# A change to a kernel

A Trainium2 kernel in Tile for eight cores. Each change is traced through the code before it is run; then its result is given, and at the end why.

## The inputs

From the reference program:

~~~python
kernel_name = 'mk_conv_seq_d1_conv_nchw512_r2_c1aab3'
_drawn_inputs = setup_float32
def setup_float32(seed: int=0):
    np.random.seed(seed)
    _w = jnp.asarray
    def _rec_inputs():
        import jax
        import jax.numpy as jnp
        _gk = jax.random.key(0)
        x = 7.22e-05 + 1 * jax.random.normal(jax.random.fold_in(_gk, 1), (4, 256, 32, 32), jnp.float32)
        return x
    x = _rec_inputs()
    def _L0_conv_setup():
        import jax, jax.numpy as jnp
        import numpy as np
        C = 256
        CQK = C // 8
        key = jax.random.key(0)
        ks = jax.random.split(key, 7)
        s = 0.02
        x = jax.random.normal(ks[0], (4, C, 32, 32), dtype=jnp.float32)
        Wq = jax.random.normal(ks[1], (CQK, C), dtype=jnp.float32) * s
        bq = jnp.zeros((CQK,), dtype=jnp.float32)
        Wk = jax.random.normal(ks[2], (CQK, C), dtype=jnp.float32) * s
        bk = jnp.zeros((CQK,), dtype=jnp.float32)
        Wv = jax.random.normal(ks[3], (C, C), dtype=jnp.float32) * s
        bv = jnp.zeros((C,), dtype=jnp.float32)
        return {'x': x, 'Wq': Wq, 'bq': bq, 'Wk': Wk, 'bk': bk, 'Wv': Wv, 'bv': bv}
    _L0_conv_all = _L0_conv_setup()
    _L0_conv_in = {k: v for k, v in _L0_conv_all.items() if k in ('Wq', 'bq', 'Wk', 'bk', 'Wv', 'bv')}
    del _L0_conv_all
    return {'x': x, 'L0_conv_Wq': _L0_conv_in['Wq'], 'L0_conv_bq': _L0_conv_in['bq'], 'L0_conv_Wk': _L0_conv_in['Wk'], 'L0_conv_bk': _L0_conv_in['bk'], 'L0_conv_Wv': _L0_conv_in['Wv'], 'L0_conv_bv': _L0_conv_in['bv']}
def setup_float32(seed=0):
    import zlib
    import numpy as np
    out = dict(_drawn_inputs(seed))
    spreads = {'L0_conv_bq': (0.0, 0.8), 'L0_conv_bk': (0.0, 0.8), 'L0_conv_bv': (0.0, 0.1)}
    factors = {'L0_conv_Wq': 4.268, 'L0_conv_Wk': 4.042, 'L0_conv_Wv': 3.241}
    for name, (base, spread) in spreads.items():
        noise = np.random.default_rng([zlib.crc32(name.encode()), seed]).standard_normal(out[name].shape)
        drawn = base * np.exp(spread * noise) if base else spread * noise
        out[name] = jnp.asarray(drawn.astype(out[name].dtype))
    for name, factor in factors.items():
        out[name] = (out[name] * factor).astype(out[name].dtype)
    return out
def setup_inputs():
    return {k: jnp.asarray(v).astype(jnp.bfloat16) for k, v in setup_float32(0).items()}
~~~

## The kernel

This version passes the check below.

~~~python
import concourse.bass as bass
from concourse import mybir
from concourse.libnrt import (
    PhysicalAddress,
    get_dma_mask_from_physical,
    logical_to_physical_core_id,
)
from concourse.masks import make_identity
P = 128
BF = mybir.dt.bfloat16
F32 = mybir.dt.float32
ACT = mybir.ActivationFunctionType
ALU = mybir.AluOpType
AX = mybir.AxisListType
ENG = mybir.EngineType
NT = 4
VW = 130
def input_shard_spec():
    return {
        "x": (("core_a", "core_b"), None, None, None),
        "L0_conv_Wv": ("hbm", None),
    }
def kernel(tc, ins, outs):
    nc = tc.nc
    x = ins["x"].rearrange("b (k p) h w -> p (b k) (h w)", p=P)
    out = outs[0].rearrange("b (k p) h w -> p (b k) (h w)", p=P).rearrange(
        "p a (t j) -> p a t j", t=NT
    )
    wq, wk, wv = ins["L0_conv_Wq"], ins["L0_conv_Wk"], ins["L0_conv_Wv"]
    bq, bk, bv = ins["L0_conv_bq"], ins["L0_conv_bk"], ins["L0_conv_bv"]
    def place(arm):
        rank = arm.logical % 8
        base = arm.logical - rank
        phys = [
            logical_to_physical_core_id(base + r, arm.node_id_4, trn_type="TRN2")
            for r in range(8)
        ]
        return rank, phys
    with (
        tc.sbuf_pool(name="sb", bufs=1) as sb,
        tc.sbuf_pool(name="wk", bufs=2) as wkp,
        tc.psum_pool(name="ps", bufs=1) as psp,
    ):
        x_sb = sb.tile([P, 2, 1024], BF, name="x_sb")
        wqk_sb = sb.tile([64, 256], BF, name="wqk_sb")
        wv_sb = sb.tile([P, 256], BF, name="wv_sb")
        bq_sb = sb.tile([32, 1], BF, name="bq_sb")
        bk_sb = sb.tile([P, 1], BF, name="bk_sb")
        bv_sb = sb.tile([P, 2], BF, name="bv_sb")
        bv32 = sb.tile([P, 2], F32, name="bv32")
        xb = sb.tile([P, 2, NT, P], F32, name="xb")
        own = [sb.tile([P, 2, 2, P], BF, name=f"own{i}") for i in range(NT)]
        recv = sb.tile([P, NT, 3, 2, 2, P], BF, name="recv")
        ident = sb.tile([P, P], BF, name="ident")
        warm = sb.tile([P, 512], BF, name="warm")
        wT = [sb.tile([P, P], BF, name=f"wT{k}") for k in range(2)]
        wvT = sb.tile([P, 2, P], BF, name="wvT")
        vT = sb.tile([P, 2, 8, VW], BF, name="vT")
        qd = sb.tile([P, NT, P], BF, name="qd")
        ka = sb.tile([P, 1024], BF, name="ka")
        junk = sb.tile([P, 512], BF, name="junk")
        with tc.collective(
            replica_groups=[list(range(8))],
            shared_outs=[recv[:], vT[:], *(t[:] for t in own)],
            sems=NT * 4 + 1,
        ) as cc:
            vsem = cc.sems[NT * 4]
            with tc.manual_schedule(
                engines={ENG.PE, ENG.Activation, ENG.DVE, ENG.SP, ENG.Pool}
            ):
                nc.sync.dma_start(out=x_sb[:, :, 0:512], in_=x[:, :, 0:512])
                nc.scalar.dma_start(out=wqk_sb[0:32, :], in_=wq[:, :])
                nc.sync.dma_start(out=wqk_sb[32:64, :], in_=wk[:, :])
                nc.sync.dma_start(out=x_sb[:, :, 512:1024], in_=x[:, :, 512:1024])
                nc.sync.dma_start(out=wv_sb[:], in_=wv[:, :])
                nc.vector.memset(warm[:], 0.0)
                nc.vector.memset(qd[0:96], 0.0)
                hv = nc.vector.partition_id() % 2
                ha = nc.scalar.partition_id() % 2
                tab = wkp.tile([P, 1], F32, name="tab")
                nc.scalar.activation(tab[:], warm[:, 0:1], ACT.Exp)
                make_identity(nc, ident[:])
                hg = nc.gpsimd.partition_id() % 2
                nc.gpsimd.dma_start(out=bk_sb[96:128, :], in_=bk[:].unsqueeze(1))
                nc.gpsimd.dma_start(out=bq_sb[:], in_=bq[:].unsqueeze(1))
                nc.gpsimd.dma_start(out=bv_sb[:], in_=bv[:].rearrange("(k p) -> p k", p=P))
                nc.gpsimd.memset(ka[0:96], -1.0)
                nc.gpsimd.memset(vT[:, 0, :, P:VW], 1.0)
                nc.gpsimd.tensor_copy(bv32[:], bv_sb[:])
                x_t = x_sb[:].rearrange("p k (t h i) -> p k t h i", t=NT, h=2)
                def residual(f, ch):
                    k = hg if ch == 0 else 1 - hg
                    nc.gpsimd.tensor_scalar(
                        xb[:, ch, 2 * f : 2 * f + 2, :],
                        x_t[:, bass.ds(k, 1), 2 * f : 2 * f + 2, bass.ds(hg, 1), :],
                        bv32[:, bass.ds(k, 1)],
                        None,
                        op0=ALU.add,
                    )
                def bank(i, shape, name, dt=F32):
                    return psp.tile(shape, dt, name=name, offset=2048 * i)
                pwm = bank(5, [P, 512], "pwm")
                for cols in (512, 512, 512, 512, 512, 256):
                    nc.tensor.matmul(
                        pwm[:, 0:cols], warm[:, 0:P], warm[:, 0:cols], start=True, stop=True
                    )
                pw = bank(1, [P, 2, 64], "pw", BF)
                for kc in range(2):
                    nc.tensor.transpose(
                        pw[:, kc, :], wqk_sb[:, kc * P : (kc + 1) * P], ident[0:64, 0:64]
                    )
                for kc in range(2):
                    nc.vector.tensor_copy(
                        wT[kc][:].rearrange("p (w g d) -> p w g d", w=2, g=2),
                        pw[:, kc, :]
                        .rearrange("p (w d) -> p w d", w=2)
                        .unsqueeze(2)
                        .to_broadcast([P, 2, 2, 32]),
                    )
                pqk = [bank(0, [P, 512], "pqk0"), bank(4, [P, 512], "pqk1")]
                def qk_mm(f):
                    for kc in range(2):
                        nc.tensor.matmul(
                            pqk[f][:],
                            wT[kc][:],
                            x_sb[:, kc, f * 512 : (f + 1) * 512],
                            start=kc == 0,
                            stop=kc == 1,
                        )
                def k_evac(f):
                    nc.scalar.activation(
                        ka[96:128, f * 512 : (f + 1) * 512],
                        pqk[f][96:128, :],
                        ACT.Identity,
                        bias=bk_sb[96:128, :],
                    )
                def q_cols(it, n, h):
                    f, t = it // 2, it % 2
                    src = pqk[f][0:32, :].rearrange("p (t h i) -> p t h i", t=2, h=2)[
                        :, t : t + n, bass.ds(h, 1), :
                    ]
                    return qd[96:128, it : it + n, :], src
                def s1_mm(it, h):
                    nc.tensor.matmul(
                        s1[it][:, h * 512 : (h + 1) * 512],
                        qd[:, it, :],
                        ka[:, h * 512 : (h + 1) * 512],
                        start=True,
                        stop=True,
                    )
                def v_proj(c):
                    pv = bank(6 + c, [P, 4, P], f"pv{c}")
                    for j in range(4):
                        jt = c * 4 + j
                        for kc in range(2):
                            nc.tensor.matmul(
                                pv[:, j, :],
                                x_sb[:, kc, jt * P : (jt + 1) * P],
                                wvT[:, kc, :],
                                start=kc == 0,
                                stop=kc == 1,
                            )
                    return pv
                def v_evac(c, pv):
                    nc.scalar.copy(vT[:, 0, c * 4 : (c + 1) * 4, 0:P], pv[:])
                row_max = {}
                s1, s2, e, acc, rec = {}, {}, {}, {}, {}
                def max_part(it, h):
                    src = s1[it][:, h * 512 : (h + 1) * 512]
                    if h == 0:
                        row_max[it] = wkp.tile([P, 2], F32, name="mh")
                        nc.vector.reduce_max(row_max[it][:, 0:1], src, axis=AX.X)
                    else:
                        nc.vector.tensor_scalar(
                            junk[:],
                            src,
                            row_max[it][:, 0:1],
                            None,
                            op0=ALU.max,
                            op1=ALU.max,
                            accum_out=row_max[it][:, 1:2],
                        )
                def full_max(it):
                    row_max[it] = wkp.tile([P, 2], F32, name="mh")
                    nc.vector.reduce_max(row_max[it][:, 1:2], s1[it][:], axis=AX.X)
                def make_diag(it):
                    m = row_max[it]
                    nc.vector.tensor_scalar(
                        qd[0:96, it, 0:96], ident[0:96, 0:96], m[0:96, 1:2], None, op0=ALU.mult
                    )
                    nc.vector.tensor_scalar(
                        qd[0:32, it, 96:128],
                        ident[96:128, 96:128],
                        m[96:128, 1:2],
                        None,
                        op0=ALU.mult,
                    )
                def sT_mm(it):
                    s2[it] = [bank(h, [P, 4, P], f"s2_{it}_{h}") for h in range(2)]
                    for jt in range(8):
                        nc.tensor.matmul(
                            s2[it][jt // 4][:, jt % 4, :],
                            ka[:, jt * P : (jt + 1) * P],
                            qd[:, it, :],
                            start=True,
                            stop=True,
                        )
                def exp(it, h):
                    if h == 0:
                        e[it] = wkp.tile([P, 8, P], BF, name="e")
                    nc.scalar.activation(e[it][:, h * 4 : (h + 1) * 4, :], s2[it][h][:], ACT.Exp)
                def av(it, ch):
                    if ch == 0:
                        acc[it] = [bank(2 + c, [P, 512], f"acc{it}_{c}") for c in range(2)]
                    n = P + 1 - ch
                    for jt in range(8):
                        nc.tensor.matmul(
                            acc[it][ch][:, 0:n],
                            e[it][:, jt, :],
                            vT[:, ch, jt, 0:n],
                            start=jt == 0,
                            stop=jt == 7,
                        )
                def recip(it):
                    rec[it] = wkp.tile([P, 1], F32, name="r")
                    nc.vector.reciprocal(rec[it][:], acc[it][0][:, P : P + 1])
                o = {}
                def scale(it, ch):
                    o[it, ch] = wkp.tile([P, P], BF, name=f"o{ch}")
                    nc.scalar.activation(
                        o[it, ch][:], acc[it][ch][:, 0:P], ACT.Copy, scale=rec[it][:]
                    )
                def pT(it, ch):
                    return acc[it][ch][:, 256:320].bitcast(BF)
                def out_t(it, ch):
                    nc.tensor.transpose(pT(it, ch), o[it, ch][:], ident[:])
                def finish(it, ch):
                    nc.vector.tensor_tensor(
                        own[it][:, ch, 0, :], pT(it, ch), xb[:, ch, it, :], op=ALU.add
                    )
                def add_bq(cols, eng):
                    dst, src = cols
                    if eng is nc.vector:
                        nc.vector.tensor_scalar(dst, src, bq_sb[:], None, op0=ALU.add)
                    else:
                        nc.scalar.activation(dst, src, ACT.Identity, bias=bq_sb[:])
                qk_mm(0)
                k_evac(0)
                pwv = bank(1, [P, 2, P], "pwv", BF)
                for kc in range(2):
                    nc.tensor.transpose(
                        pwv[:, kc, :], wv_sb[:, kc * P : (kc + 1) * P], ident[:]
                    )
                nc.vector.tensor_copy(wvT[:], pwv[:])
                qk_mm(1)
                add_bq(q_cols(0, 1, hv), nc.vector)
                add_bq(q_cols(1, 1, hv), nc.vector)
                k_evac(1)
                pv0 = v_proj(0)
                v_evac(0, pv0)
                s1[0] = bank(0, [P, 1024], "s1_0")
                s1_mm(0, 0)
                max_part(0, 0)
                residual(0, 0)
                residual(0, 1)
                pv1 = v_proj(1)
                add_bq(q_cols(2, 2, ha), nc.scalar)
                v_evac(1, pv1)
                s1_mm(0, 1)
                max_part(0, 1)
                s1[1] = bank(2, [P, 1024], "s1_1")
                s1_mm(1, 0)
                s1_mm(1, 1)
                s1[2] = bank(4, [P, 1024], "s1_2")
                s1_mm(2, 0)
                s1_mm(2, 1)
                for arm in tc.SwitchCoreId([ENG.Pool], n=256):
                    rank, phys = place(arm)
                    peer = rank ^ 1
                    pa = PhysicalAddress.from_phys(phys[peer])
                    mask = get_dma_mask_from_physical(phys[rank], phys[peer])
                    cc.remote_dma(
                        vT[:, 1].rearrange("p j c -> p (j c)"),
                        vT[:, 0].rearrange("p j c -> p (j c)"),
                        remote_sem=vsem,
                        pid=pa.pnc,
                        routing_id=pa.rid,
                        dma_engine_mask=mask,
                    )
                    cc.wait_inc(vsem, bin(mask).count("1"), acquire=[vT[:, 1]])
                residual(1, 0)
                residual(1, 1)
                make_diag(0)
                sT_mm(0)
                exp(0, 0)
                exp(0, 1)
                full_max(1)
                make_diag(1)
                s1[3] = bank(6, [P, 1024], "s1_3")
                s1_mm(3, 0)
                s1_mm(3, 1)
                av(0, 0)
                av(0, 1)
                sT_mm(1)
                max_part(2, 0)
                recip(0)
                scale(0, 0)
                scale(0, 1)
                exp(1, 0)
                exp(1, 1)
                max_part(2, 1)
                make_diag(2)
                out_t(0, 0)
                out_t(0, 1)
                finish(0, 0)
                finish(0, 1)
                sT_mm(2)
                av(1, 0)
                av(1, 1)
                max_part(3, 0)
                recip(1)
                scale(1, 0)
                scale(1, 1)
                exp(2, 0)
                exp(2, 1)
                max_part(3, 1)
                make_diag(3)
                out_t(1, 0)
                out_t(1, 1)
                finish(1, 0)
                finish(1, 1)
                sT_mm(3)
                av(2, 0)
                av(2, 1)
                recip(2)
                scale(2, 0)
                scale(2, 1)
                exp(3, 0)
                exp(3, 1)
                out_t(2, 0)
                out_t(2, 1)
                finish(2, 0)
                finish(2, 1)
                av(3, 0)
                av(3, 1)
                recip(3)
                scale(3, 0)
                scale(3, 1)
                out_t(3, 0)
                out_t(3, 1)
                finish(3, 0)
                finish(3, 1)
            for arm in tc.SwitchCoreId([ENG.Pool, ENG.SP], n=256):
                rank, phys = place(arm)
                masks = [get_dma_mask_from_physical(phys[r], phys[0]) for r in range(1, 8)]
                if rank == 0:
                    cc.wait_entry_barrier(synchronizes=[recv[:], *(t[:] for t in own)])
                    for it in range(NT):
                        for b in (0, 2, 1, 3):
                            src = own[it][:] if b == 0 else recv[:, it, b - 1]
                            n_in = 2 * sum(
                                bin(masks[r - 1]).count("1") for r in (2 * b, 2 * b + 1) if r
                            )
                            cc.wait_inc(cc.sems[it * 4 + b], n_in, acquire=[src])
                            nc.sync.dma_start(
                                out=out[:, 2 * b : 2 * b + 2, it],
                                in_=src.rearrange("p k h i -> p k (h i)"),
                            )
                else:
                    pa = PhysicalAddress.from_phys(phys[0])
                    for it in range(NT):
                        b, h = rank // 2, rank % 2
                        for ch in range(2):
                            k = ch ^ h
                            cc.remote_dma(
                                own[it][:, k, 1, :] if b == 0 else recv[:, it, b - 1, k, h, :],
                                own[it][:, ch, 0, :],
                                remote_sem=cc.sems[it * 4 + b],
                                pid=pa.pnc,
                                routing_id=pa.rid,
                                dma_engine_mask=masks[rank - 1],
                            )
~~~

## The check

Each version is built for the chip and then run in the instruction-level simulator with its race detector on. The run must end, and the outputs must be finite and agree with the reference within bounds. A version can fail by a data race, a semaphore race, a deadlock, NaN or inf, wrong values, a read of memory that it has not written, or a refusal by the build. The simulator fills memory that was never written with NaN and refuses most reads of bytes that still belong to an earlier tile. Tile gives a tile its slot at its first write; tiles of one tag take their slots in the order in which the code first writes them, while other ready work may be reordered; a deadlock over slots is found when the kernel is built.

## Change 1, to the kernel above

~~~diff
--- before.py
+++ after.py
@@ -79,11 +79,11 @@
                 ha = nc.scalar.partition_id() % 2
                 tab = wkp.tile([P, 1], F32, name="tab")
                 nc.scalar.activation(tab[:], warm[:, 0:1], ACT.Exp)
+                nc.gpsimd.dma_start(out=bk_sb[96:128, :], in_=bk[:].unsqueeze(1))
                 make_identity(nc, ident[:])
-                hg = nc.gpsimd.partition_id() % 2
-                nc.gpsimd.dma_start(out=bk_sb[96:128, :], in_=bk[:].unsqueeze(1))
                 nc.gpsimd.dma_start(out=bq_sb[:], in_=bq[:].unsqueeze(1))
                 nc.gpsimd.dma_start(out=bv_sb[:], in_=bv[:].rearrange("(k p) -> p k", p=P))
+                hg = nc.gpsimd.partition_id() % 2
                 nc.gpsimd.memset(ka[0:96], -1.0)
                 nc.gpsimd.memset(vT[:, 0, :, P:VW], 1.0)
                 nc.gpsimd.tensor_copy(bv32[:], bv_sb[:])
@@ -140,9 +140,13 @@
                         :, t : t + n, bass.ds(h, 1), :
                     ]
                     return qd[96:128, it : it + n, :], src
+                def s1_half(it, h):
+                    if isinstance(s1[it], list):
+                        return s1[it][h][:]
+                    return s1[it][:, h * 512 : (h + 1) * 512]
                 def s1_mm(it, h):
                     nc.tensor.matmul(
-                        s1[it][:, h * 512 : (h + 1) * 512],
+                        s1_half(it, h),
                         qd[:, it, :],
                         ka[:, h * 512 : (h + 1) * 512],
                         start=True,
@@ -166,7 +170,7 @@
                 row_max = {}
                 s1, s2, e, acc, rec = {}, {}, {}, {}, {}
                 def max_part(it, h):
-                    src = s1[it][:, h * 512 : (h + 1) * 512]
+                    src = s1_half(it, h)
                     if h == 0:
                         row_max[it] = wkp.tile([P, 2], F32, name="mh")
                         nc.vector.reduce_max(row_max[it][:, 0:1], src, axis=AX.X)
@@ -196,7 +200,7 @@
                         op0=ALU.mult,
                     )
                 def sT_mm(it):
-                    s2[it] = [bank(h, [P, 4, P], f"s2_{it}_{h}") for h in range(2)]
+                    s2[it] = [bank(h + (4 if it == 2 else 0), [P, 4, P], f"s2_{it}_{h}") for h in range(2)]
                     for jt in range(8):
                         nc.tensor.matmul(
                             s2[it][jt // 4][:, jt % 4, :],
@@ -253,21 +257,21 @@
                     )
                 nc.vector.tensor_copy(wvT[:], pwv[:])
                 qk_mm(1)
-                add_bq(q_cols(0, 1, hv), nc.vector)
-                add_bq(q_cols(1, 1, hv), nc.vector)
+                add_bq(q_cols(0, 2, hv), nc.vector)
                 k_evac(1)
                 pv0 = v_proj(0)
                 v_evac(0, pv0)
-                s1[0] = bank(0, [P, 1024], "s1_0")
+                add_bq(q_cols(2, 2, ha), nc.scalar)
+                s1[0] = [bank(h, [P, 512], f"s1_0_{h}") for h in range(2)]
                 s1_mm(0, 0)
                 max_part(0, 0)
+                s1_mm(0, 1)
+                max_part(0, 1)
                 residual(0, 0)
                 residual(0, 1)
+                residual(1, 0)
                 pv1 = v_proj(1)
-                add_bq(q_cols(2, 2, ha), nc.scalar)
                 v_evac(1, pv1)
-                s1_mm(0, 1)
-                max_part(0, 1)
                 s1[1] = bank(2, [P, 1024], "s1_1")
                 s1_mm(1, 0)
                 s1_mm(1, 1)
@@ -288,7 +292,6 @@
                         dma_engine_mask=mask,
                     )
                     cc.wait_inc(vsem, bin(mask).count("1"), acquire=[vT[:, 1]])
-                residual(1, 0)
                 residual(1, 1)
                 make_diag(0)
                 sT_mm(0)
@@ -301,11 +304,11 @@
                 s1_mm(3, 1)
                 av(0, 0)
                 av(0, 1)
-                sT_mm(1)
                 max_part(2, 0)
                 recip(0)
                 scale(0, 0)
                 scale(0, 1)
+                sT_mm(1)
                 exp(1, 0)
                 exp(1, 1)
                 max_part(2, 1)
@@ -315,35 +318,35 @@
                 finish(0, 0)
                 finish(0, 1)
                 sT_mm(2)
+                exp(2, 0)
+                exp(2, 1)
                 av(1, 0)
                 av(1, 1)
                 max_part(3, 0)
                 recip(1)
                 scale(1, 0)
                 scale(1, 1)
-                exp(2, 0)
-                exp(2, 1)
                 max_part(3, 1)
                 make_diag(3)
+                sT_mm(3)
+                exp(3, 0)
+                exp(3, 1)
                 out_t(1, 0)
                 out_t(1, 1)
                 finish(1, 0)
                 finish(1, 1)
-                sT_mm(3)
                 av(2, 0)
                 av(2, 1)
                 recip(2)
                 scale(2, 0)
                 scale(2, 1)
-                exp(3, 0)
-                exp(3, 1)
+                av(3, 0)
+                av(3, 1)
                 out_t(2, 0)
                 out_t(2, 1)
+                recip(3)
                 finish(2, 0)
                 finish(2, 1)
-                av(3, 0)
-                av(3, 1)
-                recip(3)
                 scale(3, 0)
                 scale(3, 1)
                 out_t(3, 0)
~~~

### Trace

1. The hunks, in diff order.
   - Pool prologue: the `bk_sb` DMA moves ahead of `make_identity`, and `hg` moves after the `bv_sb` DMA.
   - `s1_half` is new; `s1_mm` and `max_part` go through it, so `s1[it]` may be a list of two bank tiles.
   - `sT_mm`: `s2[2]` moves from banks 0, 1 to banks 4, 5.
   - q bias: one `q_cols(0, 2, hv)` on DVE replaces two calls, and `q_cols(2, 2, ha)` on Activation comes earlier.
   - `s1[0]` becomes tiles in banks 0 and 1; `s1_mm(0, 1)` and `max_part(0, 1)` come before `v_proj(1)`.
   - `residual(1, 0)` moves ahead of the Pool switch.
   - `sT_mm(1)` goes after `scale(0, 1)`; `exp(2, *)` goes before `av(1, *)`; `sT_mm(3)` and `exp(3, *)` go before `out_t(1, *)`.
   - `av(3, *)` goes before `out_t(2, *)`, and `recip(3)` goes before `finish(2, *)`.

2. Pool prologue. Is `hg` used before its definition? `residual` reads it when called, and the first call, `residual(0, 0)`, comes after the assignment. `bk_sb[96:128]` is still written by its DMA before `k_evac(0)` reads it. Closed.

3. `s1_half`. With `it = 0` it returns `s1[0][h][:]`, shape [128, 512], in bank h. With `it = 1, 2, 3` it returns `s1[it][:, h*512:(h+1)*512]`. `full_max` slices `s1[it][:]` directly, but it is called only as `full_max(1)`, which is not a list. Each matmul output is 512 fp32, one 2 KiB bank. Closed by those shapes.

4. The merged q bias. `q_cols(0, 2, hv)` gives dst `qd[96:128, 0:2, :]`, which is 32 x 2 x 128, and src `pqk[0][0:32]` sliced to 2 x 1 x 128, so the counts agree at 256 per partition. Input partitions 0-31 are PSUM and `bq_sb` is SBUF 0-31, as in the two separate calls. The columns are those the two calls wrote, tiles 0 and 1. Tiles 2 and 3 are written by Activation from `pqk[1]` before `s1_mm(2, 0)` in code order. All four columns are written before use.

5. Early banks. Bank 0 holds `pqk0`, read by `k_evac(0)` and by the merged add, both traced before `s1_mm(0, 0)`. Bank 1 holds `pwv`, read by the `wvT` copy, which precedes `s1_mm(0, 1)`. Bank 4 holds `pqk1`, read by `k_evac(1)` and the Activation add; `s1[2]` comes later. Bank 7 takes `pv1`, then `s1[3]` after `v_evac(1)`. No engine has to run a later entry of its own list to free these. `s1_mm(0, 1)` needs `ka[:, 512:1024]`, filled by `k_evac(1)`, which is earlier on Activation than `v_evac(0)`. Closed.

6. `s2` banks. `s2_0` is in 0, 1 after `max_part(0, 1)` has read `s1[0]`. `s2_1` is in 0, 1 after `exp(0, 1)`. `s2_2` is in 4, 5, where `s1[2]` was last read by `max_part(2, 1)`; that precedes `make_diag(2)` on DVE, and `sT_mm(2)` needs `make_diag(2)` anyway. `s2_3` is in 0, 1 after `exp(1, 1)`. On PE nothing after these writes touches the earlier tiles. Closed.

7. SBUF tags with two slots. `e[2]` takes the slot of `e[0]`, last read by `av(0, 1)`, ahead of `exp(2, 0)`. `e[3]` takes that of `e[1]`, last read by `av(1, 1)`; on PE that is before `sT_mm(3)`, which feeds `exp(3, 0)`, so no loop. `mh`: tile 2 needs `make_diag(0)`, tile 3 needs `make_diag(1)`; both are earlier on DVE. `r`: tile 3 needs `scale(1, 1)`, earlier. `o0`, `o1`: `o[2]` needs `out_t(0)`, and `o[3]` needs `out_t(1)`; both are earlier on PE than `av(3)`. Closed.

8. `acc` banks. `acc[it] = [bank(2 + c, [P, 512], f"acc{it}_{c}") for c in range(2)]` is untouched by the diff, so every `it` uses banks 2 and 3. The transposed output sits in the same tile: `pT` returns `acc[it][ch][:, 256:320].bitcast(BF)`, written by `out_t` on PE and read by `finish` on DVE. The lifetime of `acc[it]` therefore runs through `finish(it, ch)`.
   - Trip 0: `av(0)`, `scale(0)`, `out_t(0)`, `finish(0)`, then `av(1)`. `acc[1]` starts after the last access of `acc[0]`; fine.
   - Trip 1: `av(1)`, `scale(1)`, `sT_mm(3)`, `out_t(1)`, `finish(1)`, then `av(2)`; fine.
   - Trip 2: `av(2)`, `recip(2)`, `scale(2)`, then `av(3, 0)`, `av(3, 1)`, then `out_t(2, 0)`, `out_t(2, 1)`, `recip(3)`, `finish(2)`.

9. Can `av(3, 0)` start before `out_t(2, 0)`? Its first matmul is the first write of `acc3_0` at offset 4096, the 2 KiB that `acc2_0` occupies. `acc2_0` is released only after all its accessors, which include `out_t(2, 0)` on PE and `finish(2, 0)` on DVE. Inside `tc.manual_schedule` PE is a listed engine, and its order is the code's: `av(3, 0)`, `av(3, 1)`, `out_t(2, 0)`, `out_t(2, 1)`. So `av(3, 0)` waits for `acc2_0` to be released, while `out_t(2, 0)`, needed for that release, stands behind `av(3, 0)` in PE's queue. That is a cycle, and bank 3 has the same one through `acc3_1` and `acc2_1`.

10. Does a column split break the cycle? `av(3, 0)` uses columns 0-128 and `pT` uses 256-319, so the bytes are disjoint. But `acc3_0` and `acc2_0` are distinct whole-bank tiles of shape [P, 512], and ownership passes by tile, not by column. DVE holds a second loop: `recip(3)` reads `acc[3]` and stands ahead of `finish(2, 0)`, which must read `acc[2]` before `acc[3]` can be granted. So the disjoint columns do not help.

11. Remaining places. `residual(1, 0)` ahead of the Pool switch reads `x_sb` and `bv32`, already produced, and writes only `xb`. The `vsem` exchange and the final sends are unchanged. Nothing else found.

12. Weighing. The moves in the prologue, `s1[0]` and `s2[2]` all close. The move of `av(3, *)` ahead of `out_t(2, *)` leaves `acc[3]` waiting for a tile whose remaining accessors include `out_t(2, *)`, which comes later on the same queue, on every core and every schedule. If the bank were granted regardless, a late access to `acc[2]` would meet another tile's bytes; that is the lesser possibility. The forecast is a deadlock over the bank 2 and 3 tiles, found when the kernel is built.

Verdict before the run: it deadlocks (chance of passing: 4 in 100).

### Result

The version deadlocked.

~~~text
concourse.bass_interp.DeadlockException: Deadlock detected!
Tile acc3_0_882 (needed by I-884, InstMatmult from kernel.py::221) is waiting for a slot of tag 'offset=4096 bytes=2048 bufs=1 align_bytes=32' of pool 'ps' (bufs=1); all of that tag's slots are held by acc2_0_858.
If the tiles on a line above must be live at the same time, raise bufs= for their tag or give some of them another tag.
If tiles on the same bytes must be live at the same time, give one of them other bytes, for example with offset= or a larger ring window.
Core 0, ins I-885, InstMatmult from kernel.py::221 deadlocked waiting for instruction I-884, InstMatmult from kernel.py::221 to start in instruction I-885
Core 0, ins I-886, InstMatmult from kernel.py::221 deadlocked waiting for instruction I-885, InstMatmult from kernel.py::221 to start in instruction I-886
Core 0, ins I-894, InstMatmult from kernel.py::221 deadlocked waiting for instruction I-893, InstMatmult from kernels/tile_own_4
~~~

## Trying a fix

Step 9 found it: I-884 is the first matmul of `av(3, 0)`, `acc3_0_882` asks for offset 4096, bank 2, and `acc2_0_858` holds it. `acc[3]` needs other banks to keep the new order; 6 and 7 are free after `max_part(3, 1)`.

~~~diff
--- before.py
+++ after.py
@@ -216,5 +216,5 @@
                 def av(it, ch):
                     if ch == 0:
-                        acc[it] = [bank(2 + c, [P, 512], f"acc{it}_{c}") for c in range(2)]
+                        acc[it] = [bank(c + (6 if it == 3 else 2), [P, 512], f"acc{it}_{c}") for c in range(2)]
                     n = P + 1 - ch
                     for jt in range(8):
~~~

Both `acc[3]` tiles leave banks 2 and 3, so `out_t(2, *)` and `finish(2, *)` may follow `av(3, *)` and `recip(3)`. The new owners wait for `s1[3]`, last read by `max_part(3, 1)`; `make_diag(3)` and `sT_mm(3)` already stand between. PSUM stays at eight banks. The remaining risk is a fault elsewhere in the large change that the deadlock hid; the recounted PE, DVE and Activation orders show no other loop. Chance of passing: 91 in 100.

The patched version passed the check.

The run confirms that other banks for `acc[3]` remove the deadlock and that the change passes with them; the patched version was not run on a chip. The patch cures the fault for the check and keeps `av(3, *)` ahead of `out_t(2, *)`. It gives up no part of the change. By the code, banks 4 and 5, last read by `exp(2, 1)`, would serve too. No run tested the other hunks alone.

## Why change 1 failed

A tile placed by offset is granted its bytes at its first write, and only after the last use of the tile written earlier on them. So under `tc.manual_schedule`, where the engine of that first write is listed, no access to the earlier tile may stand behind that first write on its engine, or wait in any other way for something that comes after it. The rule comes from the message and from the check's statement of when a tile gets its slot. Before the change, `av(3, 0)` stood after `out_t(2, 1)` on PE, and `finish(2, 1)` needed nothing of `acc[3]`.

On a chip. The build stops while the instructions are being ordered, so no program exists and nothing reaches a chip.

The trace in hindsight. The forecast was right, and by the real cause: step 9 decided it, with step 8 listing the order that made it visible. Step 5 is loose where it says that `k_evac(1)` fills `ka[:, 512:1024]`: it writes partitions 96 to 127, and the other rows come from the Pool memset of `ka[0:96]`. Step 10's second loop, `recip(3)` ahead of `finish(2, 0)` on DVE, also follows from the code; the message as printed names only PE matmuls, so that loop is not shown by a run. The patched version keeps that DVE order, but `acc[3]` has other banks there, so `recip(3)` no longer depends on the release of `acc[2]`.

To carry over. When a reorder moves the first write of a tile placed by offset, or an access to the tile written earlier on its bytes, list every accessor of the old tile, including a transpose parked in its spare columns. Check that none of them stands behind the new tile's first write on a manually scheduled engine, and that none waits for something that does.
